# A change to a kernel

A Trainium2 kernel in raw Bass. Each change is traced through the code before it is run; then its result is given, and at the end why.

## The inputs

From the reference program:

~~~python
kernel_name = 'mk_gnn_preln_d4_gnn_r32_9aa2c1'
~~~

The reference program's inputs, by name, type and shape:

~~~text
x: float32 [3125, 256]
src: int32 [50000]
dst: int32 [50000]
edge_attr_5: float32 [50000, 5]
edge_weight: float32 [50000]
L0_gnn_edge_rep: float32 [6250, 256]
L0_gnn_W1: float32 [512, 256]
L0_gnn_g1: float32 [256]
L0_gnn_b1: float32 [256]
L0_gnn_W2a: float32 [256, 512]
L0_gnn_g2a: float32 [512]
L0_gnn_b2a: float32 [512]
L0_gnn_W2b: float32 [512, 256]
L0_gnn_g2b: float32 [256]
L0_gnn_b2b: float32 [256]
L0_gnn_epsilon: float32 []
L1_gnn_lin0_w: float32 [256, 256]
L1_gnn_lin0_b: float32 [256]
L1_gnn_conv_w: float32 [3, 256, 256]
L2_gnn_weight: float32 [256, 256]
L2_gnn_attn_l: float32 [4, 64]
L2_gnn_attn_r: float32 [4, 64]
L3_gnn_W1: float32 [256, 256]
L3_gnn_b1: float32 [256]
L3_gnn_W2: float32 [256, 256]
L3_gnn_b2: float32 [256]
L3_gnn_wa1: float32 [256]
L3_gnn_ba1: float32 [1]
L3_gnn_wa2: float32 [256]
L3_gnn_ba2: float32 [1]
~~~

## The kernel

This version passes the check below. Parts that the changes do not touch are left out, as marked.

~~~python
from contextlib import ExitStack
import concourse.bass as bass
from concourse import mybir
ALU = mybir.AluOpType
ACT = mybir.ActivationFunctionType
F32 = mybir.dt.float32
F32R = mybir.dt.float32r
BF16 = mybir.dt.bfloat16
F16 = mybir.dt.float16
U8 = mybir.dt.uint8
I32 = mybir.dt.int32
AX_X = mybir.AxisListType.X
P = 128
N = 3125
E = 50000
H = 256
NT = -(-N // P)
NP = NT * P
LAST = N - (NT - 1) * P
BLK = 448
NB = -(-N // BLK)
LD = NB * BLK
JH = H // P
# ... lines 24 to 33 left out
PAT = 17152
assert GRP * NG == NCH and NBAT * 8 == NCH and NPASS * 8 == KS and (NCH * P + NT * (2 * P - 1)) // (2 * P) <= KQ
BN_EPS = 1e-5
SPARE = NP * LD
TINY = 1e-20
# ... lines 39 to 44 stand in the diff
ROWS = 4
ALPHA = 0.9
VECS = (("g2a", 4), ("b2a", 4), ("g2b", 2), ("b2b", 2), ("lin0_b", 2), ("ab1", 2), ("wa1", 2))
V0 = {name: sum(n for _, n in VECS[:k]) for k, (name, _) in enumerate(VECS)}
LOADS = 6 + len(VECS) + 2
NPAIR = -(-NT // 2)
OUTT = 8
assert (NT - 1) % OUTT == 0
LG = 5
AHEAD = 1
DRAIN_AT = 3
NSPLIT = NT // LG
# ... lines 57 to 86 left out
def psum_plan():
    tg = [(j, g) for g in range(-(-NT // 4)) for j in range(JH)]
    pairs = [(g,) for g in range(-(-NT // 2))]
    dense = [key for gi in range(len(GROUPS)) for key in group_keys(gi)]
    plan = []
    def add(stage, keys, who):
        plan.extend((stage, k, who) for k in keys)
# ... lines 94 to 101 left out
    add("h2", [(j, b) for j in range(2 * JH) for b in range(NB)], "A")
    add("h3", [(j, b) for j in range(JH) for b in range(NB)], "A")
    add("back0", pairs, "V")
    add("gT1", tg, "A")
    add("x0", [(j, b) for j in range(JH) for b in range(NB)], "A")
    add("x0n", pairs, "V")
    add("dinv", [(g,) for g in range(-(-NT // 4))], "V")
    for li in range(3):
        add(f"agg1{li}", dense, "V")
        add(f"cv{li}", pairs, "V")
    for g in range(-(-NT // 4)):
        add("gT2", [(j, g) for j in range(JH)], "A")
        if g:
# ... lines 115 to 123 stand in the diff
    return plan
def gnn_kernel(nc, x, src, dst, edge_weight, edge_rep, W1, g1, b1, W2a, g2a, b2a, W2b, g2b, b2b,
               epsilon, lin0_w, lin0_b, conv_w, gat_w, attn_l, attn_r, aW1, ab1, aW2, ab2,
               wa1, ba1, wa2, ba2, out):
    plan = psum_plan()
    number = {(s, k): g for g, (s, k, _) in enumerate(plan)}
    nth, seen = [], {"A": 0, "V": 0}
    for _, _, who in plan:
        seen[who] += 1
        nth.append(seen[who])
# ... lines 134 to 139 left out
    with ExitStack() as ctx:
# ... lines 141 to 143 left out
            return ctx.enter_context(nc.semaphore(name))
        ctx.enter_context(nc.allow_non_contiguous_dma(reason="channel vectors onto partitions"))
        counts = nc.dram_tensor("counts", (SPARE + NG * P, 1), F32).ap()
        weights = nc.dram_tensor("weights", (SPARE + NG * P, 1), F32).ap()
        tab_p = nc.dram_tensor("tab_p", (NP, H), F32).ap()
# ... lines 149 to 155 stand in the diff
        W_ = NT * H
        reg_at = -(-nc.sbuf_base // 32) * 32
        reg = sb("reg", [P, 6 * W_])
        def rounded(name, at, n):
            return nc.alloc_sbuf_tensor_at(name, [P, n], F32R, offset=reg_at + 4 * at)
        def typed(name, at, n, dt):
            return nc.alloc_sbuf_tensor_at(name, [P, n], dt, offset=at)
        def view(at, *dims):
            n = 1
            for d in dims:
                n *= d
            v = reg[:, at:at + n]
            if len(dims) == 1:
                return v
            if len(dims) == 2:
                return v.rearrange("p (a b) -> p a b", a=dims[0])
            return v.rearrange("p (a b c) -> p a b c", a=dims[0], b=dims[1])
        RA, RB, RC, RD, RE, RF = (k * W_ for k in range(6))
        x_nat = view(RA, NT, H)
        g_nat = view(RB, NT, H)
        gT = view(RC, JH, NP)
# ... lines 177 to 214 left out
        assert at <= F0 + 11264
        gp = view(F0, 8, H)
        zz = [view(F0 + 8 * H + k * 4 * H, 4 * H) for k in range(ZS)]
        zsum = view(F0, 4 * H)
        dr = [typed(f"dr{k}", reg_at + 4 * (F0 + 32 * H) + 2 * k * 8 * P, 8 * P, BF16) for k in range(2)]
        oT = [rounded(f"oT{k}", F0 + 36 * H + k * 8 * P, 8 * P) for k in range(2)]
        at = F0 + 44 * H
        low = [view(at + k * P, P) for k in range(4)]
        dist0 = view(at + 4 * P, P)
        assert at + 5 * P <= 6 * W_ - NG * P
        zin = [view(F0 + 8 * H + k * 8 * H, 8, H) for k in range(3)]
# ... lines 226 to 242 stand in the diff
        wts_at = -(-nc.sbuf_base // 32) * 32
        wts = sb("wts", [P, 8 * H + 2 * XW + 6 * H + 6 * H])
        def weight(at, a, b):
            return wts[:, at:at + a * b].rearrange("p (a b) -> p a b", a=a)
        w2a = weight(0, JH, 2 * H)
        w2b = weight(4 * H, 2 * JH, H)
        lin0 = weight(8 * H, JH, H)
        gatw = weight(10 * H, JH, XW)
        w31 = weight(10 * H + 2 * XW, JH, H)
        w32 = weight(12 * H + 2 * XW, JH, H)
        CONV = 14 * H + 2 * XW
# ... lines 254 to 271 left out
        ident = sb("ident", [P, P])
# ... lines 273 to 287 left out
        vec = sb("vec", [P, 24])
# ... lines 289 to 295 left out
        el = sb("el", [P, NT, HEADS])
        al = sb("al", [P, NT, HEADS])
# ... lines 298 to 311 left out
        filled, drained_v, drained_a = names("filled", "drained_v", "drained_a")
        drained = {"V": drained_v, "A": drained_a}
        ln_var, ln_std, ln_scale, ln_out = names("ln_var", "ln_std", "ln_scale", "ln_out")
# ... lines 315 to 340 left out
        gat_w_ready, xt_stored, gi_ready, gat_loaded, edge_l, l_stored, x_plus = names(
            "gat_w_ready", "xt_stored", "gi_ready", "gat_loaded", "edge_l", "l_stored", "x_plus")
        edge_x = [sem(f"edge_x{s}") for s in range(NSPLIT)]
        gi_cleared = sem("gi_cleared")
        exp_in, exp_out = sem("exp_in"), sem("exp_out")
        late_rows, xi_ready, xj_ready, out_t, stored = names("late_rows", "xi_ready", "xj_ready", "out_t", "stored")
# ... lines 347 to 357 left out
        def empty_bank(eng, g, also=()):
            eng.wait_ge(filled, g + 1)
            return ps[bank_of[g]]
        def tiles_of(key, per):
            return range(key[-1] * per, min(NT, key[-1] * per + per))
# ... lines 363 to 369 left out
        def wait_unit_used(eng, q):
            pi, gi, t, h = unit(q)
            if t == NT - 1:
                eng.wait_ge(filled, number[passes[pi], unit_keys(gi, h)[-1]] + 1)
# ... lines 374 to 385 left out
        def high_rows(q):
# ... lines 387 to 392 left out
            if q >= ROWS:
                wait_unit_used(nc.scalar, q - ROWS)
# ... lines 395 to 418 left out
        def _(sp):
# ... lines 420 to 431 left out
            sp.dma_start(tab_p[N:NP], zeros[0:NP - N, 0:H]).then_inc(tables_stored, 16)
            wide = zeros.unsqueeze(1).to_broadcast([P, NB, BLK])
            for rows, flat, zeroed in ((counts_rows, counts, zeroed_c), (weights_rows, weights, zeroed_w)):
                for t in range(NT):
                    sp.dma_start(rows[t * P:(t + 1) * P].rearrange("r (a b) -> r a b", a=NB), wide).then_inc(zeroed, 16)
# ... lines 437 to 497 left out
            sp.dma_start(gatw[:, :, 0:H], gat_w.rearrange("(j p) n -> p j n", p=P)).then_inc(w_loaded, 16)
            sp.dma_start(w31, aW1.rearrange("(j p) n -> p j n", p=P)).then_inc(w_loaded, 16)
            sp.dma_start(w32, aW2.rearrange("(j p) n -> p j n", p=P)).then_inc(w_loaded, 16)
            for (name, n), v in zip(VECS, (g2a, b2a, g2b, b2b, lin0_b, ab1, wa1)):
                o = V0[name]
                sp.dma_start(vec[:, o:o + n], v.rearrange("(j p) -> p j", p=P)).then_inc(w_loaded, 16)
            sp.dma_start(epsc[:, 1:2], ba1.unsqueeze(0).to_broadcast([P, 1])).then_inc(w_loaded, 16)
            sp.dma_start(epsc[:, 2:3], ba2.unsqueeze(0).to_broadcast([P, 1])).then_inc(w_loaded, 16)
            for pi in range(4):
                stream(pi)
                if pi == 0:
                    sp.wait_ge(filled, number["Q", (12,)] + 1)
# ... lines 510 to 520 stand in the diff
            stream(4)
            for k, t0 in enumerate(range(0, NT - 1, OUTT)):
                sp.wait_ge(drained_v, nth[number["back3", ((t0 + OUTT - 1) // 2,)]])
                sp.dma_start(out[t0 * P:(t0 + OUTT) * P].rearrange("(t p) c -> p t c", p=P),
                             x_nat[:, t0:t0 + OUTT, :]).then_inc(stored, 16)
            sp.wait_ge(drained_v, nth[number["back3", (NPAIR - 1,)]])
            sp.dma_start(out[(NT - 1) * P:(NT - 1) * P + 48], x_nat[0:48, NT - 1, :]).then_inc(stored, 16)
            sp.dma_start(out[(NT - 1) * P + 48:N], x_nat[48:LAST, NT - 1, :]).then_inc(stored, 16)
            sp.wait_ge(stored, 16 * ((NT - 1) // OUTT + 2))
        @block.gpsimd
        def _(pool):
            pool.memset(ident[:, :], 0.0).then_inc(consts_ready, 1)
            pool.memset(ones[:, :], 1.0).then_inc(consts_ready, 1)
            pool.wait_ge(consts_ready, 2)
            pool.affine_select(out=ident[:, :], in_=ident[:, :], compare_op=ALU.not_equal, fill=1.0,
                               base=0, pattern=[[-1, P]], channel_multiplier=1).then_inc(consts_ready, 1)
            pool.iota(cols[:, :], [[1, P]], base=0, channel_multiplier=0, allow_small_or_imprecise_dtypes=True).then_inc(consts_ready, 1)
            pool.affine_select(out=prior[:, :], in_=ones[:, :], compare_op=ALU.is_gt, fill=0.0,
                               base=0, pattern=[[-1, P]], channel_multiplier=1).then_inc(consts_ready, 1)
            pool.affine_select(out=after_p[:, :], in_=ones[:, :], compare_op=ALU.is_gt, fill=0.0,
                               base=0, pattern=[[1, P]], channel_multiplier=-1).then_inc(consts_ready, 1)
            pool.iota(steps[:, :], [[1, KS]], base=0, channel_multiplier=0, allow_small_or_imprecise_dtypes=True).then_inc(consts_ready, 1)
            pool.iota(my_row, [[0, 1]], base=0, channel_multiplier=1, allow_small_or_imprecise_dtypes=True).then_inc(consts_ready, 1)
            pool.iota(spare, [[P, NG]], base=SPARE, channel_multiplier=1, allow_small_or_imprecise_dtypes=True).then_inc(consts_ready, 1)
            pool.iota(k_col, [[P, 4]], base=0, channel_multiplier=1, allow_small_or_imprecise_dtypes=True).then_inc(consts_ready, 1)
# ... lines 546 to 603 left out
            pool.wait_ge(l_stored, 16)
            for t in range(NT):
                pool.indirect_dma_start(el[:, t, :], None, tab_l,
                                        bass.IndirectOffsetOnAxis(ap=i_src[:, t:t + 1], axis=0)).then_inc(edge_l, 16)
            pool.wait_ge(xt_stored, 16 * NSPLIT)
# ... lines 609 to 616 stand in the diff
            def emptied(ins):
                ins.then_inc(drained_a, 1)
            def layernorm(k, before=lambda q: None, stage=None, dest=None):
                def apply(q):
                    act.wait_ge(ln_scale, k * (NT // LG) + q + 1)
                    for t in range(q * LG, (q + 1) * LG):
                        act.activation(g_nat[:, t, :], x_nat[:, t, :], ACT.Relu, bias=sc[:, 3, t:t + 1],
                                       scale=sc[:, 2, t:t + 1]).then_inc(ln_out, 1)
                    if stage:
                        copy_groups(q * LG // 4)
                copied = [0]
                def copy_groups(upto):
                    for g in range(copied[0], upto):
                        ts = tiles_of((g,), 4)
                        for j in range(JH):
                            bank = empty_bank(act, number[stage, (j, g)])
# ... lines 633 to 638 stand in the diff
                for q in range(NT // LG):
                    before(q)
                    act.wait_ge(ln_var, k * (NT // LG) + q + 1)
                    ts = slice(q * LG, (q + 1) * LG)
                    act.activation(sc[:, 1, ts], sc[:, 0, ts], ACT.Sqrt).then_inc(ln_std, 1)
                    if q:
                        apply(q - 1)
                apply(NT // LG - 1)
                if stage:
# ... lines 648 to 653 stand in the diff
                emptied(act.activation(xt_nat[:, ts[0]:ts[-1] + 1, H:XW],
                                       bank[:, 0:len(ts) * 2 * HEADS].rearrange("p (t c) -> p t c", c=2 * HEADS), ACT.Copy))
            def copy_pairs(stage, dest):
                for g in range(-(-NT // 2)):
                    q = number[stage, (g,)]
                    bank = empty_bank(act, q)
                    ts = tiles_of((g,), 2)
                    emptied(act.activation(dest[:, ts[0]:ts[-1] + 1, :],
# ... lines 662 to 691 left out
            act.dma_start(nat(tab_p), g_nat[:, 0:NT - 1, :]).then_inc(tables_stored, 16)
            act.dma_start(tab_p[(NT - 1) * P:(NT - 1) * P + 48], g_nat[0:48, NT - 1, :]).then_inc(tables_stored, 16)
            act.dma_start(tab_p[(NT - 1) * P + 48:N], g_nat[48:LAST, NT - 1, :]).then_inc(tables_stored, 16)
            load_cells(4)
            for i in range(NBAT):
# ... lines 697 to 704 left out
                if i == 30:
                    act.wait_ge(centred, 2)
                    act.wait_ge(tables_stored, 16 * 4)
                    act.activation(lhs_r[RB][:, :], q_nat, ACT.Copy).then_inc(q_high_ready, 1)
            for i in range(NPASS):
                for q in range(4 * i, 4 * i + 4):
                    act.wait_ge(z_ready, q + 1)
                    act.activation(zz[q % ZS][:, 2 * H:4 * H], zz[q % ZS][:, 0:2 * H], ACT.Square).then_inc(sq_ready, 1)
                    for c in (2 * q, 2 * q + 1) if i < NBAT else ():
                        act.activation(dist[c % 2], cols[:, :], ACT.Abs, bias=t_nlo[:, c:c + 1]).then_inc(dist_ready, 1)
                        act.wait_ge(dist_ready, c + 1)
                        wait(act, deg_done, c - 3)
                        act.activation(low[c % 4], dist[c % 2], ACT.Relu, bias=1.0, scale=-1.0).then_inc(low_ready, 1)
# ... lines 718 to 722 left out
            act.activation(gT[:, :, :], gT[:, :, :], ACT.Identity, scale=epsc[:, 3:4]).then_inc(gT_scaled, 1)
# ... lines 724 to 726 left out
            def high_step(pi, s):
                ts = slice(s * LG, (s + 1) * LG)
                got = en if pi == 0 else view(lhs_at[pi][1], NT, H)
                high_lhs(pi, s, lhs_split(pi, 0)[:, ts, :], got[:, ts, :])
# ... lines 731 to 737 left out
            for stage, dest, nj in (("h2", h2T, 2 * JH), ("h3", h3T, JH)):
                if stage == "h3":
                    act.wait_ge(filled, number["h2", (2 * JH - 1, NB - 1)] + 1)
# ... lines 741 to 746 left out
                act.activation(sc[:, 1, 0:nj], sc[:, 0, 0:nj], ACT.Sqrt).then_inc(bnn_std, 1)
# ... lines 748 to 754 left out
            act.wait_ge(filled, number["h3", (JH - 1, NB - 1)] + 1)
            for j in range(JH):
                for b in range(NB):
                    bank = empty_bank(act, number["x0", (j, b)])
                    emptied(act.activation(x0T[:, j, b * BLK:(b + 1) * BLK], bank[:, 0:BLK], ACT.Relu,
                                           bias=vec[:, V0["lin0_b"] + j:V0["lin0_b"] + j + 1]))
            for q in range(PU, PU + ROWS):
                high_rows(q)
            for li in range(3):
                for gi in range(NPAIR) if li else ():
                    ts = slice(2 * gi, min(NT, 2 * gi + 2))
                    high_lhs(1 + li, gi, lhs_split(1, 0)[:, ts, :], out_pair[gi % 2][:, 0:ts.stop - ts.start, :])
                high_pass(1 + li, ROWS)
                if li < 2:
                    for q in range((2 + li) * PU, (2 + li) * PU + ROWS):
                        high_rows(q)
            layernorm(2, stage="gT2", dest=gT2)
            copy_pairs("xt", xt_nat[:, :, 0:H])
            def exponentials(q):
                for s in ((0, 1) if q == 0 else (q + 1,)):
                    if s < NSPLIT:
                        act.wait_ge(exp_in, s + 1)
# ... lines 777 to 790 stand in the diff
                                       bias=epsc[:, 1:2]))
            act.wait_ge(drained_a, nth[number["a1", (NB - 1,)]])
            def sigmoid(u):
                if u >= ROWS:
                    act.wait_ge(att_mul, u - ROWS + 1)
                _, gi, t, h = unit(u)
                if gi == 0 and h == 0 and t % LG == 0:
                    act.wait_ge(xj_ready, t // LG + 1)
                c0 = unit_blocks(gi, h)[0] * BLK
                act.activation(att[u % ROWS][:, 0:unit_width(u)], a1row[:, c0:c0 + unit_width(u)], ACT.Sigmoid,
# ... lines 801 to 806 stand in the diff
                high_rows(4 * PU + u)
        @block.tensor
        def _(pe):
            def open_bank(g):
# ... lines 811 to 833 stand in the diff
                        wait_block(block_ready, min(NB - 1, ((ts[-1] + 1) * P - 1) // BLK))
                    for t in ts:
                        for k in range(nk):
                            m = pe.matmul(bank[:, (t - ts[0]) * width:(t - ts[0] + 1) * width],
                                          lhs[:, k, t * P:(t + 1) * P], rhs[:, base + k, :],
                                          start=(k == 0), stop=(k == nk - 1))
                    m.then_inc(filled, 1)
            def wait_block(name, b):
# ... lines 842 to 850 stand in the diff
                        for k in range(nk):
                            if ready is not None and j == 0 and b == 0:
                                pe.wait_ge(*ready(k))
                            m = pe.matmul(bank[:, 0:BLK], w[:, k, j * P:(j + 1) * P], rhs[:, k, b * BLK:(b + 1) * BLK],
                                          start=(k == 0), stop=(k == nk - 1))
                        m.then_inc(filled, 1)
            def back(stage, src_T, block_ready=None, tail=None):
                for gi in range(-(-NT // 2)):
                    bank = open_bank(number[stage, (gi,)])
                    ts = tiles_of((gi,), 2)
                    if block_ready:
                        wait_block(block_ready, min(NB - 1, ((ts[-1] + 1) * P - 1) // BLK))
# ... lines 863 to 868 left out
                    m.then_inc(filled, 1)
            def dense(pi):
                name = passes[pi]
                for q in range(pi * PU, (pi + 1) * PU):
                    _, gi, t, h = unit(q)
                    blocks = unit_blocks(gi, h)
                    if gi == 0 and h == 0:
                        if pi == 1:
                            pe.wait_ge(drained_v, nth[number["x0n", (t // 2,)]])
                        else:
                            pe.wait_ge(lhs_low, lhs_step(pi, t // LG if pi in (0, 4) else t // 2))
                    pe.wait_ge(rows_low, q + 1)
                    high, low = rows_split(pi, q), low_part(q)
                    for j in range(JH):
                        lhs = [lhs_split(pi, part)[:, t, j * P:(j + 1) * P] for part in range(2)]
                        for part, rows in ((0, high), (0, low), (1, high)):
                            for b in blocks:
                                g = number[name, (GROUPS[gi][0], j, b)]
                                first = t == 0 and part == 0 and rows is high
                                last = t == NT - 1 and part == 1
# ... lines 889 to 891 left out
                                if last:
                                    m.then_inc(filled, 1)
# ... lines 894 to 906 left out
            for f, (flat, ready) in enumerate(((f_dst, (raw_cvt, 1)), (f_src, (raw_cvt, 2)), (raw_w, (raw_ready, 16 * 9)))):
                bank = open_bank(number["ix", (f,)])
                pe.wait_ge(*ready)
                for b in range(4):
                    m = pe.transpose(bank[:, b * P:(b + 1) * P], flat[:, b, :], ident[:, :])
                m.then_inc(filled, 1)
# ... lines 913 to 915 left out
            pe.matmul(bank[:, 32:32 + NT], ones[:, :], tot[:, :], start=True, stop=True).then_inc(filled, 1)
# ... lines 917 to 920 left out
            pe.wait_ge(drained_a, nth[number["erT", (JH - 1, 6)]])
            node_rows("Q", erT, w1, base=JH)
            to_T("hT", g_nat, ln_out, 0)
            pe.wait_ge(drained_a, nth[number["hT", (JH - 1, 6)]])
            node_rows("P", gT, w1)
            group_totals(1)
            for k, nat_t in enumerate((g_nat, q_nat)):
                bank = open_bank(number["mean", (k,)])
                pe.wait_ge(drained_a, nth[number["P" if k == 0 else "Q", (NPAIR - 1,)]])
                for t in range(NT):
                    m = pe.matmul(bank[:, 0:H], ones[:, :], nat_t[:, t, :], start=(t == 0), stop=(t == NT - 1))
                m.then_inc(filled, 1)
            group_totals(2)
            pe.wait_ge(drained_v, nth[number["mean", (1,)]])
# ... lines 935 to 1016 left out
            pe.wait_ge(drained_a, nth[number["gT1", (JH - 1, 6)]])
            node_cols("x0", lin0, gT, JH, JH)
            pe.wait_ge(drained_a, nth[number["x0", (JH - 1, NB - 1)]])
            pe.wait_ge(sup_tail, 1)
            back("x0n", x0T)
            for gi in range(-(-NT // 4)):
# ... lines 1023 to 1027 left out
                m.then_inc(filled, 1)
            for li in range(3):
# ... lines 1030 to 1032 left out
                node_rows(f"cv{li}", supT, conv, base=li * JH, block_ready=f"agg1{li}")
            pe.wait_ge(gat_w_ready, 2 * JH)
            def logit_group(g):
                pe.wait_ge(drained_a, nth[number["gT2", (JH - 1, g)]])
                bank = open_bank(number["lg", (g,)])
                ts = tiles_of((g,), 4)
                for t in ts:
                    for k in range(JH):
                        o = (t - ts[0]) * 2 * HEADS
                        m = pe.matmul(bank[:, o:o + 2 * HEADS], gT2[:, k, t * P:(t + 1) * P],
                                      gatw[:, k, H:XW], start=(k == 0), stop=(k == JH - 1))
# ... lines 1044 to 1057 stand in the diff
            dense(4)
            back("back3", outT, block_ready="agg3", tail=out_t)
        @block.vector
        def _(v):
            step = Signal(ctx.enter_context(nc.semaphore("dve_step")))
            loop_signals = [step]
            def do(ins):
                v.wait_ge(step.sem, step.on(ins))
            def emptied(ins):
# ... lines 1067 to 1073 stand in the diff
                    do(v.reciprocal(sc[:, 2, ts], sc[:, 1, ts]))
                    v.scalar_tensor_tensor(sc[:, 3, ts], mv[:, ts, 0], -1.0, sc[:, 2, ts], ALU.mult, ALU.mult).then_inc(ln_scale, 1)
                for q in range(NT // LG):
                    ready(q)
                    ts = slice(q * LG, (q + 1) * LG)
                    for t in range(q * LG, (q + 1) * LG):
                        last = v.bn_stats(stats[:, t, :], x_nat[:, t, :])
                    do(last)
                    for t in range(q * LG, (q + 1) * LG):
                        last = v.bn_aggr(mv[:, t, :], stats[:, t, :])
                    do(last)
# ... lines 1085 to 1091 stand in the diff
                return slice(ts[0], ts[-1] + 1), bank[:, 0:len(ts) * H].rearrange("p (t c) -> p t c", c=H)
            def step_pairs(q):
                return range(-(-q * LG // 2), -(-min(NT, (q + 1) * LG) // 2))
            def add_pairs(stage, pairs):
                for gi in pairs:
                    ts, got = pair_bank(stage, gi)
                    emptied(v.tensor_tensor(x_nat[:, ts, :], x_nat[:, ts, :], got, ALU.add))
                after(number[stage, (pairs[-1],)])
# ... lines 1100 to 1111 left out
            v.scalar_tensor_tensor(cell_cp, f_dst, float(LD), f_src, ALU.mult, ALU.add).then_inc(cells_ready_cp, 1)
# ... lines 1113 to 1203 left out
            for t in range(NT):
# ... lines 1205 to 1209 left out
                last = v.copy_predicated(pos, mask_t, scan[t % 2])
            last.then_inc(scanned, 1)
            v.wait_ge(scanned, 1)
            group_cells(1)
            v.wait_ge(filled, number["erT", (JH - 1, 6)] + 1)
# ... lines 1215 to 1242 left out
            for i in range(NBAT):
# ... lines 1244 to 1246 left out
                if i == 33:
                    v.wait_ge(q_high_ready, 1)
                    v.tensor_tensor(q_low[:, :], q_nat.rearrange("p t c -> p (t c)"), lhs_r[RB][:, :].bitcast(F32), ALU.subtract).then_inc(q_ready, 1)
# ... lines 1250 to 1360 left out
            def low_step(pi, s):
                ts = slice(s * LG, (s + 1) * LG)
                low_lhs(pi, s, ts, (en if pi == 0 else view(lhs_at[pi][1], NT, H))[:, ts, :])
# ... lines 1364 to 1366 left out
            def edge_new(s):
                for t in range(s * LG, (s + 1) * LG):
                    last = v.scalar_tensor_tensor(en[:, t, :], nb_row[:, :], cnt[:, t:t + 1], en[:, t, :], ALU.mult, ALU.subtract)
                last.then_inc(lhs_in, 1)
            def drain_agg0(gi):
                for key in group_keys(gi):
                    bank = empty_bank(v, number["agg0", key])
                    _, j, b = key
                    bs = slice(b * BLK, (b + 1) * BLK)
                    emptied(v.scalar_tensor_tensor(uT[:, j, bs], bank[:, 0:BLK], neg_a[:, j:j + 1], gT[:, j, bs],
                                                   ALU.mult, ALU.add))
            for s in range(NSPLIT):
                edge_new(s)
                low_step(0, s)
                for q in range(s * ROWS, (s + 1) * ROWS):
                    low_rows(q)
            v.wait_ge(w_loaded, 16 * LOADS)
            v.wait_ge(gT_scaled, 1)
            low_pass(0, NSPLIT * ROWS, drain_agg0)
# ... lines 1386 to 1392 stand in the diff
                for j in range(nj):
                    for b in range(NB):
                        v.wait_ge(drained_a, nth[number[stage, (j, b)]])
                        last = v.bn_stats(stats[:, j * NB + b, :], src_T[:, j, b * BLK:min(N, (b + 1) * BLK)])
                do(last)
                for j in range(nj):
                    last = v.bn_aggr(mv[:, j, :], stats[:, j * NB:(j + 1) * NB, :])
                do(last)
                v.tensor_scalar(sc[:, 0, 0:nj], mv[:, 0:nj, 1], BN_EPS, None, ALU.add).then_inc(bnn_var, 1)
                v.wait_ge(bnn_std, r + 1)
                do(v.reciprocal(sc[:, 2, 0:nj], sc[:, 1, 0:nj]))
                do(v.tensor_tensor(sc[:, 2, 0:nj], sc[:, 2, 0:nj], vec[:, V0[gam]:V0[gam] + nj], ALU.mult))
                do(v.tensor_tensor(sc[:, 3, 0:nj], mv[:, 0:nj, 0], sc[:, 2, 0:nj], ALU.mult))
                v.tensor_tensor(sc[:, 3, 0:nj], vec[:, V0[bet]:V0[bet] + nj], sc[:, 3, 0:nj], ALU.subtract).then_inc(bnn_scale, 1)
            v.memset(h3T[:, :, LD:NP], 0.0).then_inc(tail0, 1)
            layernorm(1, lambda q: add_pairs("back0", step_pairs(q)))
            v.wait_ge(filled, number["h3", (JH - 1, NB - 1)] + 1)
            v.memset(x0T[:, :, LD:NP], 0.0)
            v.memset(supT[:, :, LD:NP], 0.0).then_inc(sup_tail, 1)
            v.wait_ge(filled, number["x0", (JH - 1, NB - 1)] + 1)
# ... lines 1413 to 1429 left out
            def drain_agg1(li, gi):
                for key in group_keys(gi):
                    bank = empty_bank(v, number[f"agg1{li}", key])
                    _, j, b = key
                    bs = slice(b * BLK, (b + 1) * BLK)
# ... lines 1435 to 1440 left out
            for li in range(3):
                low_pass(1 + li, ROWS, lambda gi: drain_agg1(li, gi))
# ... lines 1443 to 1455 left out
                if li < 2:
                    low_pair(2 + li, NPAIR - 1)
            def last_layer(q):
                for gi in step_pairs(q):
                    ts, got = pair_bank("cv2", gi)
                    pair = out_pair[gi % 2][:, 0:ts.stop - ts.start, :]
                    emptied(v.scalar_tensor_tensor(pair, got, 0.0, lhs_split(1, 0)[:, ts, :].bitcast(F32), ALU.max, ALU.add))
                    do(v.tensor_tensor(x_nat[:, ts, :], x_nat[:, ts, :], lhs_split(1, 1)[:, ts, :].bitcast(F32), ALU.add))
                    after(number["cv2", (gi,)])
                    do(v.tensor_tensor(x_nat[:, ts, :], x_nat[:, ts, :], pair, ALU.add))
            layernorm(2, last_layer)
            def logits(q):
# ... lines 1468 to 1474 stand in the diff
            def mix_heads(q):
                for s in ((0, 1) if q == 0 else (q + 1,)):
                    if s < NSPLIT:
                        logits(s)
                ts = slice(q * LG, (q + 1) * LG)
                v.wait_ge(exp_out, q + 1)
                do(v.tensor_reduce(am[:, 0, ts], al[:, ts, :], AX_X, ALU.add))
# ... lines 1482 to 1501 stand in the diff
                    n = pair.stop - pair.start
                    emptied(v.tensor_tensor(xj_nat[:, pair, :], got, ab2row.unsqueeze(1).to_broadcast([P, n, H]), ALU.add))
                after(number["xj", (step_pairs(s)[-1],)])
                v.scalar_tensor_tensor(xj_nat[:, ts, :], xj_nat[:, ts, :], 0.2, xj_nat[:, ts, :], ALU.mult,
                                       ALU.max).then_inc(lhs_in, 1)
                v.wait_ge(lhs_in, lhs_step(4, s))
                for t in range(s * LG, (s + 1) * LG):
                    last = v.tensor_tensor_reduce(products[t % LG], xj_nat[:, t, :], wa2row, 1.0, 0.0, ALU.mult,
# ... lines 1510 to 1524 stand in the diff
                    _, j, b = key
                    emptied(v.tensor_copy(outT[:, j, b * BLK:(b + 1) * BLK], bank[:, 0:BLK]))
            def count_att(u):
                q, w = 4 * PU + u, unit_width(u)
                v.wait_ge(att_sig, u + 1)
                v.wait_ge(ring_full[q % RING], 16 * (q // RING + 1))
                v.tensor_tensor(ring[q % RING][:, 0:w], att[u % ROWS][:, 0:w], ring[q % RING][:, 0:w],
                                ALU.mult).then_inc(att_mul, 1)
            for u in range(AHEAD):
                count_att(u)
            for u in range(PU):
                if u + AHEAD < PU:
# ... lines 1537 to 1546 stand in the diff
        'L1_gnn_lin0_b', 'L1_gnn_conv_w', 'L2_gnn_weight', 'L2_gnn_attn_l', 'L2_gnn_attn_r', 'L3_gnn_W1',
        'L3_gnn_b1', 'L3_gnn_W2', 'L3_gnn_b2', 'L3_gnn_wa1', 'L3_gnn_ba1', 'L3_gnn_wa2', 'L3_gnn_ba2']
def kernel(**inputs):
    import numpy as _np
    import concourse.bacc as _bacc
# ... lines 1552 to 1565 left out
~~~

## The check

Each version is built for the chip and then run in the instruction-level simulator with its race detector on. The run must end, and the outputs must be finite and agree with the reference within bounds. A version can fail by a data race, a semaphore race, a deadlock, NaN or inf, wrong values, a read of memory that it has not written, or a refusal by the build. The simulator fills memory that was never written with NaN and refuses most reads of bytes that still belong to an earlier tile.

## Change 1, to the kernel above

~~~diff
--- before.py
+++ after.py
@@ -39,6 +39,7 @@
 HEADS = 4
 OC = H // HEADS
 XW = H + 2 * HEADS
+XE = H + HEADS
 GROUPS = ((0, 4), (4, 3))
 UW = 2 * BLK
 RING = 6
@@ -115,9 +116,10 @@
             add("lg", [(g - 1,)], "A")
     add("lg", [(-(-NT // 4) - 1,)], "A")
     add("xt", pairs, "A")
-    add("gT3", tg, "A")
-    add("xj", pairs, "V")
-    add("xi", [(j, b) for j in range(JH) for b in range(NB)], "A")
+    for g in range(-(-NT // 4)):
+        add("gT3", [(j, g) for j in range(JH)], "A")
+        add("xj", [(k,) for k in (2 * g, 2 * g + 1) if k < NPAIR], "V")
+        add("xi", [(j, g) for j in range(JH)], "A")
     add("a1", [(b,) for b in range(NB)], "A")
     add("agg3", dense, "V")
     add("back3", pairs, "V")
@@ -149,7 +151,7 @@
         zbuf = nc.dram_tensor("zbuf", (P, KS, H), F32).ap()
         cells = nc.dram_tensor("cells", (NCH, P), F32).ap()
         low_rows_d = nc.dram_tensor("low_rows_d", (KS, P), BF16).ap()
-        tab_x = nc.dram_tensor("tab_x", (NP, XW), F32).ap()
+        tab_x = nc.dram_tensor("tab_x", (NP, XE), F32).ap()
         tab_l = nc.dram_tensor("tab_l", (NP, HEADS), F32).ap()
         counts_rows = counts[0:SPARE].rearrange("(r c) o -> r (c o)", c=LD)
         weights_rows = weights[0:SPARE].rearrange("(r c) o -> r (c o)", c=LD)
@@ -226,17 +228,17 @@
         hot_d = [view(F0 + k * 8 * P, 8, P) for k in range(2)]
         var_t, mean_t = view(F0, H), view(F0 + H, H)
         uT, h2T, h3T = view(RD, JH, NP), view(RE, 2 * JH, NP), view(RD, JH, NP)
-        lhs_at = ((RB, RE), (RB, RC), (RB, RC), (RB, RC), (RB, RE))
+        lhs_at = ((RB, RE), (RB, RC), (RB, RC), (RB, RC), (RB, RF))
         DR = (NB - 1) * BLK
         rows_at = (tuple(RF + DR + k * UW for k in range(ROWS)),) * 4 + (
-            (RF + LD, RF + LD + UW, RD + ROWS * UW, RD + (ROWS + 1) * UW),)
-        assert DR + ROWS * UW <= W_ and LD + 2 * UW <= W_ and (ROWS + 2) * UW <= W_
+            tuple(RD + LD + (ROWS + k) * UW for k in range(ROWS)),)
+        assert DR + ROWS * UW <= W_ and LD + 2 * ROWS * UW <= 2 * W_
         supT, x0T, dinv_row = view(RD, JH, NP), view(RE, JH, NP), view(RF, DR)
         gT2 = view(RF, JH, NP)
-        xt_nat, xt_edge = view(RD, NT, XW), view(RD + NT * XW, NT, XW)
-        mix = view(RD, NT, H)
-        xiT, xj_nat, a1row = view(RD, JH, NP), view(RE, NT, H), view(RF, LD)
-        att = [view(RD + k * UW, UW) for k in range(ROWS)]
+        xt_nat, xt_edge = view(RD, NT, XW), view(RD, NT, XE)
+        xiT, xj_nat, a1row = view(RD + NT * XE, JH, LD), view(RF, NT, H), view(RD, LD)
+        assert NT * XE + JH * LD <= 2 * W_
+        att = [view(RD + LD + k * UW, UW) for k in range(ROWS)]
         outT = view(RC, JH, NP)
         w1 = sb("w1", [P, 2 * JH, H])
         w1_flat = w1[:, :, :].rearrange("p a b -> p (a b)")
@@ -510,11 +512,11 @@
                     sp.dma_start(attn[:, 0, :], attn_l.rearrange("h d -> (h d)").unsqueeze(0).to_broadcast([P, H])).then_inc(gat_loaded, 16)
                     sp.dma_start(attn[:, 1, :], attn_r.rearrange("h d -> (h d)").unsqueeze(0).to_broadcast([P, H])).then_inc(gat_loaded, 16)
             sp.wait_ge(drained_a, nth[number["lg", (-(-NT // 4) - 1,)]])
-            sp.dma_start(tab_l.rearrange("(t p) c -> p t c", p=P), xt_nat[:, :, H:H + HEADS]).then_inc(l_stored, 16)
+            sp.dma_start(tab_l.rearrange("(t p) c -> p t c", p=P), xt_nat[:, :, XE:XW]).then_inc(l_stored, 16)
             for s in range(NSPLIT):
                 sp.wait_ge(drained_a, nth[number["xt", (((s + 1) * LG - 1) // 2,)]])
                 sp.dma_start(tab_x[s * LG * P:(s + 1) * LG * P].rearrange("(t p) c -> p t c", p=P),
-                             xt_nat[:, s * LG:(s + 1) * LG, :]).then_inc(xt_stored, 16)
+                             xt_nat[:, s * LG:(s + 1) * LG, 0:XE]).then_inc(xt_stored, 16)
             sp.wait_ge(filled, number["h3", (JH - 1, NB - 1)] + 1)
             sp.dma_start(ab2row, ab2.unsqueeze(0).to_broadcast([P, H])).then_inc(gat_loaded, 16)
             sp.dma_start(wa2row, wa2.unsqueeze(0).to_broadcast([P, H])).then_inc(gat_loaded, 16)
@@ -609,8 +611,10 @@
             for t in range(NT):
                 pool.indirect_dma_start(xt_edge[:, t, :], None, tab_x,
                                         bass.IndirectOffsetOnAxis(ap=i_dst[:, t:t + 1], axis=0)).then_inc(edge_x[t // LG], 16)
-            pool.wait_ge(ln_out, 4 * NT)
-            pool.tensor_tensor(x_nat, x_nat, g_nat, ALU.add).then_inc(x_plus, 1)
+            for s in range(NSPLIT):
+                ts = slice(s * LG, (s + 1) * LG)
+                pool.wait_ge(ln_out, 3 * NT + (s + 1) * LG)
+                pool.tensor_tensor(x_nat[:, ts, :], x_nat[:, ts, :], g_nat[:, ts, :], ALU.add).then_inc(x_plus, 1)
         @block.scalar
         def _(act):
             act_step = Signal(ctx.enter_context(nc.semaphore("act_step")))
@@ -633,6 +637,8 @@
                             emptied(act.activation(dest[:, j, ts[0] * P:(ts[-1] + 1) * P], bank[:, 0:len(ts) * P], ACT.Copy))
                         if stage == "gT2" and g:
                             copy_logits(g - 1)
+                        if stage == "gT3":
+                            copy_node_i(g)
                     copied[0] = upto
                 if stage == "hT":
                     act.wait_ge(drained_v, 3)
@@ -648,6 +654,11 @@
                     copy_groups(-(-NT // 4))
                 if stage == "gT2":
                     copy_logits(-(-NT // 4) - 1)
+            def copy_node_i(b):
+                for j in range(JH):
+                    bank = empty_bank(act, number["xi", (j, b)])
+                    emptied(act.activation(xiT[:, j, b * BLK:(b + 1) * BLK], bank[:, 0:BLK], ACT.Identity,
+                                           bias=vec[:, V0["ab1"] + j:V0["ab1"] + j + 1]))
             def copy_logits(g):
                 ts = tiles_of((g,), 4)
                 bank = empty_bank(act, number["lg", (g,)])
@@ -777,14 +788,9 @@
                         ts = slice(s * LG, (s + 1) * LG)
                         act.activation(al[:, ts, :], al[:, ts, :], ACT.Exp).then_inc(exp_out, 1)
             layernorm(3, exponentials, "gT3", gT)
-            act.wait_ge(x_plus, 1)
-            for s in range(NSPLIT):
+            for s in range(NSPLIT - 1):
+                act.wait_ge(x_plus, s + 1)
                 high_step(4, s)
-            for j in range(JH):
-                for b in range(NB):
-                    bank = empty_bank(act, number["xi", (j, b)])
-                    emptied(act.activation(xiT[:, j, b * BLK:(b + 1) * BLK], bank[:, 0:BLK], ACT.Identity,
-                                           bias=vec[:, V0["ab1"] + j:V0["ab1"] + j + 1]))
             for b in range(NB):
                 bank = empty_bank(act, number["a1", (b,)])
                 emptied(act.activation(a1row[:, b * BLK:(b + 1) * BLK], bank[:, 0:BLK], ACT.Identity,
@@ -801,6 +807,8 @@
                                bias=a2[:, t:t + 1]).then_inc(att_sig, 1)
             for u in range(AHEAD):
                 sigmoid(u)
+            act.wait_ge(x_plus, NSPLIT)
+            high_step(4, NSPLIT - 1)
             for u in range(PU):
                 if u + AHEAD < PU:
                     sigmoid(u + AHEAD)
@@ -811,23 +819,25 @@
                 if prev_of[g] is not None:
                     pe.wait_ge(drained[plan[prev_of[g]][2]], nth[prev_of[g]])
                 return ps[bank_of[g]]
+            def to_T_group(stage, gi, src_nat, done, base):
+                for j in range(JH):
+                    bank = open_bank(number[stage, (j, gi)])
+                    ts = tiles_of((gi,), 4)
+                    for t in ts:
+                        if done is not None:
+                            pe.wait_ge(done, base + t + 1)
+                        m = pe.transpose(bank[:, (t - ts[0]) * P:(t - ts[0] + 1) * P],
+                                         src_nat[:, t, j * P:(j + 1) * P], ident[:, :])
+                    m.then_inc(filled, 1)
             def to_T(stage, src_nat, done, base, behind=None):
                 for gi in range(-(-NT // 4)):
-                    for j in range(JH):
-                        bank = open_bank(number[stage, (j, gi)])
-                        ts = tiles_of((gi,), 4)
-                        for t in ts:
-                            if done is not None:
-                                pe.wait_ge(done, base + t + 1)
-                            m = pe.transpose(bank[:, (t - ts[0]) * P:(t - ts[0] + 1) * P],
-                                             src_nat[:, t, j * P:(j + 1) * P], ident[:, :])
-                        m.then_inc(filled, 1)
+                    to_T_group(stage, gi, src_nat, done, base)
                     if behind and gi:
                         behind(gi - 1)
                 if behind:
                     behind(gi)
-            def node_rows(stage, lhs, rhs, width=H, per=2, nk=JH, base=0, block_ready=None):
-                for gi in range(-(-NT // per)):
+            def node_rows(stage, lhs, rhs, width=H, per=2, nk=JH, base=0, block_ready=None, pairs=range(NPAIR)):
+                for gi in pairs:
                     bank = open_bank(number[stage, (gi,)])
                     ts = tiles_of((gi,), per)
                     if block_ready:
@@ -842,9 +852,9 @@
                 for b0, nb in GROUPS:
                     if b0 <= b < b0 + nb:
                         pe.wait_ge(drained_v, nth[number[name, (b0, JH - 1, b)]])
-            def node_cols(stage, w, rhs, nj, nk, ready=None, block_ready=None):
+            def node_cols(stage, w, rhs, nj, nk, ready=None, block_ready=None, of=range(NB)):
                 for j in range(nj):
-                    for b in range(NB):
+                    for b in of:
                         bank = open_bank(number[stage, (j, b)])
                         if block_ready and j == 0:
                             wait_block(block_ready, b)
@@ -1044,14 +1054,15 @@
                 m.then_inc(filled, 1)
             to_T("gT2", g_nat, ln_out, 2 * NT, behind=logit_group)
             node_rows("xt", gT2, gatw[:, :, 0:H])
-            to_T("gT3", g_nat, ln_out, 3 * NT)
-            pe.wait_ge(drained_a, nth[number["gT3", (JH - 1, 6)]])
-            node_rows("xj", gT, w32)
-            node_cols("xi", w31, gT, JH, JH)
+            for g in range(-(-NT // 4)):
+                to_T_group("gT3", g, g_nat, ln_out, 3 * NT)
+                pe.wait_ge(drained_a, nth[number["gT3", (JH - 1, g)]])
+                node_rows("xj", gT, w32, pairs=range(2 * g, min(NPAIR, 2 * g + 2)))
+                node_cols("xi", w31, gT, JH, JH, of=(g,))
             for b in range(NB):
                 bank = open_bank(number["a1", (b,)])
                 for k in range(JH):
-                    pe.wait_ge(xi_ready, k * NB + b + 1)
+                    pe.wait_ge(xi_ready, JH * b + k + 1)
                     m = pe.matmul(bank[:, 0:BLK], vec[:, V0["wa1"] + k:V0["wa1"] + k + 1].to_broadcast([P, P]),
                                   xiT[:, k, b * BLK:(b + 1) * BLK], start=(k == 0), stop=(k == JH - 1))
                 m.then_inc(filled, 1)
@@ -1067,7 +1078,7 @@
                 ins.then_inc(drained_v, 1)
             def after(g):
                 v.wait_ge(drained_v, nth[g])
-            def layernorm(k, ready=lambda q: None):
+            def layernorm(k, ready=lambda q: None, behind=lambda q: None):
                 def scales(q):
                     ts = slice(q * LG, (q + 1) * LG)
                     v.wait_ge(ln_std, k * (NT // LG) + q + 1)
@@ -1085,7 +1096,11 @@
                     v.tensor_scalar(sc[:, 0, ts], mv[:, ts, 1], BN_EPS, None, ALU.add).then_inc(ln_var, 1)
                     if q:
                         scales(q - 1)
+                    if q >= 2:
+                        behind(q - 2)
                 scales(NT // LG - 1)
+                behind(NT // LG - 2)
+                behind(NT // LG - 1)
             def pair_bank(stage, gi):
                 bank = empty_bank(v, number[stage, (gi,)])
                 ts = tiles_of((gi,), 2)
@@ -1386,7 +1401,7 @@
             v.wait_ge(gat_loaded, 32)
             for k, (side, j) in enumerate((side, j) for side in range(2) for j in range(JH)):
                 do(v.tensor_tensor(attn_tmp[:, 0, :], gatw[:, j, 0:H], attn[:, side, :], ALU.mult))
-                v.tensor_reduce(gatw[:, j, H + side * HEADS:H + (side + 1) * HEADS],
+                v.tensor_reduce(gatw[:, j, XW - (side + 1) * HEADS:XW - side * HEADS],
                                 attn_tmp[:, 0, :].rearrange("p (h d) -> p h d", h=HEADS), AX_X, ALU.add).then_inc(gat_w_ready, 1)
                 v.wait_ge(gat_w_ready, k + 1)
             for r, (stage, src_T, nj, gam, bet) in enumerate((("h2", h2T, 2 * JH, "g2a", "b2a"), ("h3", h3T, JH, "g2b", "b2b"))):
@@ -1468,7 +1483,7 @@
                 ts = slice(q * LG, (q + 1) * LG)
                 v.wait_ge(edge_l, 16 * NT)
                 v.wait_ge(edge_x[q], 16 * LG)
-                do(v.tensor_tensor(al[:, ts, :], el[:, ts, :], xt_edge[:, ts, H + HEADS:XW], ALU.add))
+                do(v.tensor_tensor(al[:, ts, :], el[:, ts, :], xt_edge[:, ts, H:XE], ALU.add))
                 do(v.scalar_tensor_tensor(al[:, ts, :], al[:, ts, :], 0.01, al[:, ts, :], ALU.mult, ALU.max))
                 do(v.tensor_reduce(am[:, 0, ts], al[:, ts, :], AX_X, ALU.max))
                 v.tensor_tensor(al[:, ts, :], al[:, ts, :], bcast(am[:, 0, ts], HEADS), ALU.subtract).then_inc(exp_in, 1)
@@ -1482,20 +1497,17 @@
                 do(v.reciprocal(am[:, 1, ts], am[:, 0, ts]))
                 do(v.tensor_tensor(al[:, ts, :], al[:, ts, :], bcast(am[:, 1, ts], HEADS), ALU.mult))
                 for hd in range(HEADS):
-                    last = v.tensor_tensor(mix[:, ts, hd * OC:(hd + 1) * OC], xt_edge[:, ts, hd * OC:(hd + 1) * OC],
+                    last = v.tensor_tensor(xt_edge[:, ts, hd * OC:(hd + 1) * OC], xt_edge[:, ts, hd * OC:(hd + 1) * OC],
                                            al[:, ts, hd:hd + 1].to_broadcast([P, LG, OC]), ALU.mult)
                 do(last)
-                do(v.tensor_tensor(mix[:, ts, 0:2 * OC], mix[:, ts, 0:2 * OC], mix[:, ts, 2 * OC:H], ALU.add))
-                do(v.tensor_tensor(mix[:, ts, 0:OC], mix[:, ts, 0:OC], mix[:, ts, OC:2 * OC], ALU.add))
+                do(v.tensor_tensor(xt_edge[:, ts, 0:2 * OC], xt_edge[:, ts, 0:2 * OC], xt_edge[:, ts, 2 * OC:H], ALU.add))
+                do(v.tensor_tensor(xt_edge[:, ts, 0:OC], xt_edge[:, ts, 0:OC], xt_edge[:, ts, OC:2 * OC], ALU.add))
                 for hd in range(HEADS):
                     last = v.tensor_tensor(x_nat[:, ts, hd * OC:(hd + 1) * OC], x_nat[:, ts, hd * OC:(hd + 1) * OC],
-                                           mix[:, ts, 0:OC], ALU.add)
+                                           xt_edge[:, ts, 0:OC], ALU.add)
                 do(last)
-            v.wait_ge(xt_stored, 16 * NSPLIT)
-            layernorm(3, mix_heads)
-            v.wait_ge(gat_loaded, 64)
             products = [w2a_flat[:, k * H:(k + 1) * H] for k in range(4)] + [w2b[:, 2, :]]
-            for s in range(NSPLIT):
+            def node_j(s):
                 ts = slice(s * LG, (s + 1) * LG)
                 for gi in step_pairs(s):
                     pair, got = pair_bank("xj", gi)
@@ -1510,15 +1522,24 @@
                                                   ALU.add, a2[:, t:t + 1])
                 do(last)
                 v.tensor_scalar(a2[:, ts], a2[:, ts], epsc[:, 2:3], None, ALU.add).then_inc(xj_ready, 1)
-                if s:
-                    low_step(4, s - 1)
-            low_step(4, NSPLIT - 1)
-            for j in range(JH):
+            def node_i(s):
                 for b in range(NB):
-                    v.wait_ge(drained_a, nth[number["xi", (j, b)]])
-                    bs = slice(b * BLK, (b + 1) * BLK)
-                    v.scalar_tensor_tensor(xiT[:, j, bs], xiT[:, j, bs], 0.2, xiT[:, j, bs], ALU.mult,
-                                           ALU.max).then_inc(xi_ready, 1)
+                    if min(NT, -(-(b + 1) * BLK // P)) in range(s * LG + 1, (s + 1) * LG + 1):
+                        for j in range(JH):
+                            v.wait_ge(drained_a, nth[number["xi", (j, b)]])
+                            bs = slice(b * BLK, (b + 1) * BLK)
+                            v.scalar_tensor_tensor(xiT[:, j, bs], xiT[:, j, bs], 0.2, xiT[:, j, bs], ALU.mult,
+                                                   ALU.max).then_inc(xi_ready, 1)
+            def nodes(s):
+                node_j(s)
+                node_i(s)
+                if s == NSPLIT - 2:
+                    low_step(4, 0)
+            v.wait_ge(xt_stored, 16 * NSPLIT)
+            v.wait_ge(gat_loaded, 64)
+            layernorm(3, mix_heads, nodes)
+            low_step(4, 1)
+            low_step(4, 2)
             def drain_out(gi):
                 for key in group_keys(gi):
                     bank = empty_bank(v, number["agg3", key])
@@ -1537,10 +1558,12 @@
                     count_att(u + AHEAD)
                 if u == GU + DRAIN_AT:
                     drain_out(0)
+                if u in (2 * LG, 4 * LG):
+                    low_step(4, 2 + u // (2 * LG))
                 low_rows(4 * PU + u)
             drain_out(1)
             v.memset(outT[:, :, LD:NP], 0.0).then_inc(out_t, 1)
-            v.wait_ge(x_plus, 1)
+            v.wait_ge(x_plus, NSPLIT)
             add_pairs("back3", range(NPAIR))
 _INS = ['x', 'src', 'dst', 'edge_weight', 'L0_gnn_edge_rep', 'L0_gnn_W1', 'L0_gnn_g1', 'L0_gnn_b1', 'L0_gnn_W2a',
         'L0_gnn_g2a', 'L0_gnn_b2a', 'L0_gnn_W2b', 'L0_gnn_g2b', 'L0_gnn_b2b', 'L0_gnn_epsilon', 'L1_gnn_lin0_w',
~~~

### Trace

1. Hunks in diff order.
- Adds `XE` = 260.
- Plan: `gT3`, `xj`, `xi` are interleaved per group g (0..6). This touches PSUM bank order and the `filled` and `drained_a` numbers.
- `tab_x` rows shrink from 264 to 260.
- Layout: pass 4 low operand goes to RF, the pass 4 rows and `att` go into RD/RE, `xt_edge` goes over `xt_nat`, `mix` is removed, and `xiT`, `xj_nat`, `a1row` move.
- SP: `tab_l` takes columns 260:264 and `tab_x` takes 0:260.
- Pool: the residual add is split in five, `x_plus` reaching 5.
- ACT: `copy_node_i(g)` follows each `gT3` group copy. The `xi` loop after the layernorm goes. `high_step(4, 4)` comes after `sigmoid(0)`.
- PE: `to_T_group`, the `pairs=` and `of=` arguments, the per-group loop, and the `xi_ready` index `JH * b + k + 1`.
- DVE: layernorm gets `behind`, called with q-2. The attention column order changes. Mixing is done in place in `xt_edge`. `nodes` holds `node_j`, `node_i` and one `low_step`. The remaining `low_step` calls are spread, and the final wait is `x_plus` >= 5.

2. Numbers: NT=25, NPAIR=13, NB=7, LG=5, NSPLIT=5, W_=6400, RD=19200, RE=25600, RF=32000, LD=3136, UW=896. `xt_nat` covers 19200..25800 and `xt_edge` 19200..25700. `xiT` covers 25700..31972, `a1row` 19200..22336, `att` 22336..25920 and the pass 4 rows 25920..29504. The asserts give 12772 <= 12800 and 10304 <= 12800, so both hold.

3. Do the gathers overwrite `xt_nat` before it is stored? Pool waits `l_stored` >= 16 and `xt_stored` >= 80, each the full increment of its DMAs, before the first `xt_edge` gather. The Trainium skill's DMA page says only the full count means the data has landed. The pool waits close this one.

4. Attention columns: side 0 (left) is written to `gatw` 260:264 and side 1 to 256:260. `tab_l` takes `XE:XW` (left), and `logits` reads `xt_edge[:, ts, H:XE]` (right). The pairing is the same as before.

5. Does `a1row` overwrite `xt_edge` while it is still read? The `a1` matmuls follow `gT3` group 6 on PE. That group needs `ln_out` 100, which needs the last `scales`, issued after `mix_heads(4)` and its `do(last)`. The order holds. The pass 4 rows lie over `xiT`, but `high_rows(4 * PU + u)` on ACT comes after the wait for the drained last `a1`, so the PE reads of `xiT` are complete.

6. Split residual add: Pool waits `ln_out` >= 75 + 5(s+1), so ACT has read that slice of `x_nat` and written that slice of `g_nat`. ACT overwrites RB in `high_step(4, s)` only after `x_plus` >= s+1 and after the `gT3` copies of all groups. No conflict is visible.

7. The interleaved waits are next, run by hand for layernorm 3. DVE runs `ready(q)`, the statistics, `ln_var`, then `scales(q - 1)`, then `if q >= 2: behind(q - 2)`.
- q=0: `mix_heads(0)`, `ln_var` to 16.
- q=1: `mix_heads(1)`, `ln_var` to 17, `scales(0)` takes `ln_scale` to 16.
- q=2: `mix_heads(2)`, `ln_var` to 18, `scales(1)` takes `ln_scale` to 17, then `behind(0)` = `nodes(0)` = `node_j(0)`.

8. What does `node_j(0)` need? `step_pairs(0)` is `range(0, -(-5 // 2))` = 0, 1, 2. Pair 2 holds tiles 4 and 5. In the new plan, `xj` pair 2 belongs to g=1, as `k in (2 * g, 2 * g + 1)`. `pair_bank` goes through `eng.wait_ge(filled, g + 1)`, so DVE waits there until PE has filled pair 2.

9. What does PE need for pair 2? In its loop at g=1 it transposes tiles 4..7, needing `ln_out` up to 75+8. It then runs `pe.wait_ge(drained_a, nth[number["gT3", (JH - 1, g)]])` with g=1, and only then `node_rows("xj", ..., pairs=range(2, 4))`. So ACT must have copied `gT3` group 1.

10. When does ACT copy group 1? Each `apply(q)` ends in `copy_groups(q * LG // 4)`, which copies groups from `copied[0]` up to that bound.
- `apply(0)`: bound 0, nothing.
- `apply(1)`: bound 5 // 4 = 1, group 0 only, with its `xi` blocks.
- `apply(2)`: bound 10 // 4 = 2, group 1.
Although `apply(1)` has produced tiles 5..9, so that all of group 1 is ready to transpose, its copy stands behind `apply(2)`.

11. Can `apply(2)` start? Its first line is `act.wait_ge(ln_scale, k * (NT // LG) + q + 1)` = 15+2+1 = 18. The 18th increment comes from `scales(2)`, which DVE issues in its trip q=3, after `behind(0)` has returned. Before that, ACT in trip q=3 also meets `exponentials(3)`, waiting `exp_in` >= 5, and `logits(4)` belongs to `mix_heads(3)`, again DVE trip q=3. ACT is therefore stopped even before `apply(2)`.

12. The ring is: DVE in `node_j(0)` waits for `filled` of `xj` pair 2; PE waits for `drained_a` of `gT3` (1, 1); ACT waits for `exp_in` 5 and then `ln_scale` 18; DVE issues both only after `node_j(0)`. Could another engine raise any of them? On the printed lines `exp_in` and `ln_scale` are incremented only by DVE, and `drained_a` only through ACT's `emptied`, in ACT's order. Nothing breaks the ring, and no timing matters. In the old code the `xj` drains came after `layernorm(3, mix_heads)` had returned, so DVE had already issued all its `scales`.

13. Remaining place: `low_step(4, 0)` in `nodes(3)` comes before `node_j(4)`, while ACT's `high_step(4, 0)` comes after `copy_node_i(6)`. From `xj` pair 10 to `xi` (1, 6) is eight plan entries, so with a plain rotation of eight banks PE would also wait there for an undrained pair 10. The lines setting `bank_of` are left out, so this is only possible. The tables behind `lhs_split` for RF are left out as well.

14. Weighing: the layout, column order and residual split close on printed waits. The cycle at `nodes(0)` is met on every schedule and comes first; the one in step 13 would lie later. The forecast is a hang: DVE, PE and ACT waiting on each other in layernorm 3, trip q=2, before any output is stored.

Verdict before the run: it deadlocks (chance of passing: 3 in 100).

### Result

The version deadlocked.

~~~text
DeadlockException: Deadlock detected!
simulate(): machine quiescent with 32 timeline(s) still parked — deadlock:
  core 0 I-11483: parked on SemWait { wait: SyncWait { sync_type: semaphore, id: 219, ant_name: Some("exp_in"), wait_mode: sem_ge_imm, wait_value: Some(5), wait_reg: None }, receive_overhead_ns: 8 }
  core 0 I-1627: parked on SemWait { wait: SyncWait { sync_type: semaphore, id: 193, ant_name: Some("ring_used"), wait_mode: sem_ge_imm, wait_value: Some(385), wait_reg: None }, receive_overhead_ns: 0 }
  core 0 I-27989: parked on SemWait { wait: SyncWait { sync_type: semaphore, id: 114, ant_name: Some("drained_a"), wait_mode: sem_ge_imm, wait_value: Some(164), wait_reg: None }, receive_overhead_ns: 12 }
[cut]
~~~

## Trying a fix

Steps 7 to 12 found it: `exp_in` 5 is ACT stopped at trip 3, `drained_a` 164 likely PE; the cut message omits DVE. `nodes(0)` must follow `mix_heads(3)` and `scales(2)`. Step 13's likely second ring needs `low_step(4, 0)` after `node_j(4)`.

~~~diff
--- before.py
+++ after.py
@@ -1097,7 +1097,8 @@
                     if q:
                         scales(q - 1)
-                    if q >= 2:
-                        behind(q - 2)
+                    if q >= 3:
+                        behind(q - 3)
                 scales(NT // LG - 1)
+                behind(NT // LG - 3)
                 behind(NT // LG - 2)
                 behind(NT // LG - 1)
@@ -1534,5 +1535,5 @@
                 node_j(s)
                 node_i(s)
-                if s == NSPLIT - 2:
+                if s == NSPLIT - 1:
                     low_step(4, 0)
             v.wait_ge(xt_stored, 16 * NSPLIT)
~~~

`nodes(0)` now follows `scales(2)`, so `apply(2)` copies group 1; `nodes(1)` likewise follows `scales(3)`, and the rest follow `scales(4)`. With an eight-bank rotation each `xi` group needs, of DVE's drains, at most the previous group's `xj` pairs, drained in time. Pair 10 is drained before DVE waits for ACT's high part. The left-out bank assignment, aliases of `a2` and bodies of `high_lhs` and `low_lhs` remain the risk, since the hang hid everything later. Chance of passing: 80 in 100.

The patched version passed the check.

The pass confirms that the first ring is gone; no chip ran the patched version. The patch cures it but gives up some overlap: `nodes(0)` and `nodes(1)` run a trip later, `nodes(2)` runs after the loop, and `low_step(4, 0)` follows slice 4; `nodes(3)` and `nodes(4)` keep their places after `scales(4)`. The cause's "must follow" holds only with ACT's order kept: `apply(1)` could copy group 1, and `high_step(4, 0)` could move earlier. The `low_step` hunk guessed at left-out `bank_of` lines and was not tested alone.

## Why change 1 failed

The rule comes from the code: each engine meets its waits in program order, so an engine may wait for another's product only if that product needs nothing that the first engine issues later. Before the change, the `xj` drains came after `layernorm(3, mix_heads)`, when DVE had issued every `ln_scale` and `exp_in` increment. A chip run was not made, but the same waits would hang it; the Trainium skill's page on debugging hangs lists unsatisfiable semaphore waits as a cause.

The trace in hindsight. The forecast was right. Steps 10 to 12 decided it: copy bound 1, then the `exp_in` wait, which the message shows parked.

Step 13 rested on left-out lines for `bank_of`. Its count recomputes: pairs 10, 11, two `xi`, two `gT3`, pair 12, two `xi` put `xi` (1, 6) eight entries after pair 10. The runs do not settle that second ring: the first stops earlier, and the patched version has `low_step(4, 0)` after `node_j(4)`, which has drained pair 10.

To carry over. When consumer work is folded into a software-pipelined loop on one engine, run each engine's trips side by side and check that the producer's copies for that trip, including a pair straddling two slices, are issued before that engine waits for anything that the consumer issues only after it has drained that trip's product.
